# A change to a kernel

A Trainium2 kernel in raw Bass. Each change is traced through the code before it is run; then its result is given, and at the end why.

## The inputs

From the reference program:

~~~python
kernel_name = 'mk_gnn_preln_d1_gnn_r8_f166b4'
_drawn_inputs = setup_inputs
def setup_inputs(seed: int=0):
    np.random.seed(seed)
    _w = jnp.asarray
    def _rec_inputs():
        import jax
        import jax.numpy as jnp
        _gk = jax.random.key(seed)
        x = -0.000202 + 1 * jax.random.normal(jax.random.fold_in(_gk, 1), (12500, 64), jnp.float32)
        src = jax.random.randint(jax.random.fold_in(_gk, 2), (400000,), 0, 12500, jnp.int32)
        dst = jnp.minimum((12500 * jax.random.uniform(jax.random.fold_in(_gk, 3), (400000,)) ** 2.0).astype(jnp.int32), 99999)
        _o = jnp.argsort(dst, stable=True)
        src = src[_o]
        dst = dst[_o]
        edge_attr_16 = 0.000283511 + 1.00007 * jax.random.normal(jax.random.fold_in(_gk, 11), (400000, 16), jnp.float32)
        return (x, src, dst, edge_attr_16)
    x, src, dst, edge_attr_16 = _rec_inputs()
    def _L0_gnn_setup():
        import jax, jax.numpy as jnp
        import numpy as np
        N_NODES = 12500
        N_EDGES = 150000
        HIDDEN = 64
        EDGE_DIM = 16
        LN_EPS = 1e-06
        key = jax.random.key(seed)
        ks = jax.random.split(key, 10)
        node_features = jax.random.normal(ks[0], (N_NODES, HIDDEN), dtype=jnp.float32)
        edge_index = jax.random.randint(ks[1], (2, N_EDGES), 0, N_NODES, dtype=jnp.int64)
        edge_features = jax.random.normal(ks[2], (N_EDGES, EDGE_DIM), dtype=jnp.float32)
        s1 = 1.0 / np.sqrt(HIDDEN + EDGE_DIM)
        W1 = jax.random.normal(ks[3], (HIDDEN + EDGE_DIM, HIDDEN), dtype=jnp.float32) * s1
        b1 = jnp.zeros((HIDDEN,), dtype=jnp.float32)
        s2 = 1.0 / np.sqrt(HIDDEN)
        W2 = jax.random.normal(ks[4], (HIDDEN, HIDDEN), dtype=jnp.float32) * s2
        b2 = jnp.zeros((HIDDEN,), dtype=jnp.float32)
        s3 = 1.0 / np.sqrt(2 * HIDDEN)
        W3 = jax.random.normal(ks[5], (2 * HIDDEN, HIDDEN), dtype=jnp.float32) * s3
        b3 = jnp.zeros((HIDDEN,), dtype=jnp.float32)
        ln_scale = jnp.ones((HIDDEN,), dtype=jnp.float32)
        ln_bias = jnp.zeros((HIDDEN,), dtype=jnp.float32)
        return {'node_features': node_features, 'edge_features': edge_features, 'edge_index': edge_index, 'W1': W1, 'b1': b1, 'W2': W2, 'b2': b2, 'W3': W3, 'b3': b3, 'ln_scale': ln_scale, 'ln_bias': ln_bias}
    _L0_gnn_all = _L0_gnn_setup()
    _L0_gnn_in = {k: v for k, v in _L0_gnn_all.items() if k in ('W1', 'b1', 'W2', 'b2', 'W3', 'b3', 'ln_scale', 'ln_bias')}
    del _L0_gnn_all
    return {'x': x, 'src': src, 'dst': dst, 'edge_attr_16': edge_attr_16, 'L0_gnn_W1': _L0_gnn_in['W1'], 'L0_gnn_b1': _L0_gnn_in['b1'], 'L0_gnn_W2': _L0_gnn_in['W2'], 'L0_gnn_b2': _L0_gnn_in['b2'], 'L0_gnn_W3': _L0_gnn_in['W3'], 'L0_gnn_b3': _L0_gnn_in['b3'], 'L0_gnn_ln_scale': _L0_gnn_in['ln_scale'], 'L0_gnn_ln_bias': _L0_gnn_in['ln_bias']}
def setup_inputs(seed=0):
    import zlib
    import numpy as np
    out = dict(_drawn_inputs(seed))
    spreads = {'L0_gnn_b1': (0.0, 0.1),
     'L0_gnn_b2': (0.0, 0.1),
     'L0_gnn_b3': (0.0, 0.773),
     'L0_gnn_ln_scale': (1.0, 0.2),
     'L0_gnn_ln_bias': (0.0, 0.1)}
    factors = {}
    for name, (base, spread) in spreads.items():
        noise = np.random.default_rng([zlib.crc32(name.encode()), seed]).standard_normal(out[name].shape)
        drawn = base * np.exp(spread * noise) if base else spread * noise
        out[name] = jnp.asarray(drawn.astype(out[name].dtype))
    for name, factor in factors.items():
        out[name] = (out[name] * factor).astype(out[name].dtype)
    return out
~~~

## The kernel

This version passes the check below. Parts that the changes do not touch are left out, as marked.

~~~python
from contextlib import ExitStack
import concourse.bass as bass
from concourse import mybir
F32 = mybir.dt.float32
I32 = mybir.dt.int32
BF16 = mybir.dt.bfloat16
ALU = mybir.AluOpType
ACT = mybir.ActivationFunctionType
AX = mybir.AxisListType
P = 128
T = 5
SLOTS = 5
RAW = 10
# ... lines 14 to 18 left out
UNITS = 2
UPDS = 3
BANK = 512
G = 8
# ... lines 23 to 31 stand in the diff
    NCH = MAINS + SIDES
    D = KE // T
    NT = NCH * T
    MIX = SLOTS + 1
    STEPS = 2 * SLOTS
    SUPER = STEPS + 1
    DENSE = SIDES - RAW
    S = DENSE - 1
    PRE0 = MIX * RAW
    PRE = MAINS - SLOTS * RAW - STEPS * S
    SUPER0 = PRE0 + PRE
    MAIN0 = SLOTS * RAW + PRE
    FINAL = NCH - 1
    LANE = A1 * G
    PADDED = P * LANE
    PIECES = 3
    NJ = N // NP
# ... lines 49 to 55 left out
    assert SUPER0 + SUPER * S == FINAL and PRE >= STEPS and PRE % 2 == 0 and RAW == NB and NJ % (2 * BJ) == 0 and NJ % FJ == 0
    assert QS <= 8 and NCH <= 2 * BANK and PADDED >= N and G * H == BANK and HALVES[-1][1] == A1
    table = nc.dram_tensor("table", (PADDED, H), F32, kind="Internal").ap()
# ... lines 59 to 61 left out
    table_v = table[0:N, :].rearrange("(p j) h -> p (j h)", p=NP)
    lanes_v = table.rearrange("(b q) h -> b (q h)", b=P)
    PAD = (PADDED - N) * H // H
    pad_v = table[N:PADDED, :].rearrange("(p m) h -> p (m h)", p=PADDED - N)
    out_v = out.rearrange("(p j) h -> p (j h)", p=NP)
    parts = [(0, MAIN_P), (MAIN_P, NP)]
    with ExitStack() as ctx:
        def sb(name, shape, dt=F32):
            return ctx.enter_context(nc.sbuf_tensor(name, shape, dt))
        def sem(name):
            return ctx.enter_context(nc.semaphore(name))
# ... lines 73 to 75 left out
        LANES = A1 * PIECES * G * H // 2
        lanes = region[:, 0:LANES].bitcast(BF16).rearrange("p (a c n) -> p a c n", a=A1, c=PIECES)
        at = LANES
        lane_hot = []
        for lo, hi in HALVES:
            words = (hi - lo) * P // 2
            lane_hot.append(region[:, at:at + words].bitcast(BF16).rearrange("p (a e) -> p a e", e=P))
            at += words
        stage = region[:, at:at + 2 * G * H]
        key = region[:, at:at + T * P].bitcast(I32)
        picked = region[:, at + T * P:at + T * P + G * H]
        assert at + max(2 * G * H, T * P + G * H) <= 2 * NJ * H
# ... lines 88 to 113 left out
        src_all = sb("src_all", [P, (MAINS + SLOTS) * T], I32)
        side_all = sb("side_all", [P, SIDES * T], I32)
        dst_all = sb("dst_all", [P, NT], I32)
        rel = dst_all[:].bitcast(F32)
        idx = sb("idx", [P, SLOTS, T], I32)
        edge = sb("edge", [KE + 1, MIX, P])
        rows = sb("rows", [P, MIX, T * H])
        raw = sb("raw", [P, RAW * T * H])
        raw_total = sb("raw_total", [P, RAW * T])
        raw_mean = sb("raw_mean", [P, RAW * T])
        raw_var = sb("raw_var", [P, RAW * T])
        raw_std = sb("raw_std", [P, RAW * T])
        raw_rstd = sb("raw_rstd", [P, RAW * T])
        msg = sb("msg", [P, 3, T, H + 1])
        hot = sb("hot", [P, T, W])
        sums_all = sb("sums_all", [P, N + W])
# ... lines 130 to 135 left out
        span_q = sb("span_q", [Q, QS], I32)
        shift_q = sb("shift_q", [Q, QS], I32)
        count_q = sb("count_q", [Q, QS])
        lo_row = sb("lo_row", [1, NCH])
        count_row = sb("count_row", [1, NCH])
        base_tab = sb("base_tab", [1, NCH], I32)
# ... lines 142 to 147 stand in the diff
        agg_in = sums[:, 0:N].rearrange("k (p j) -> k j p", p=NP)
        raw_sq = big[:, 0:RAW * T * H // 2]
        zero_row = big[0:1, RAW * T * H // 2:RAW * T * H // 2 + NCH]
        raw_h = h_blk[:, 0, 0:T * H]
# ... lines 152 to 163 left out
        ps_edge = [bank(0), bank(1), bank(2)]
# ... lines 165 to 171 left out
        x_landed = [sem(f"x_landed{s}") for s in range(FB)]
        w_landed, dst_landed, src_landed = sem("w_landed"), sem("dst_landed"), sem("src_landed")
        first_src_landed, raw_landed = sem("first_src_landed"), sem("raw_landed")
        table_stored, r_stored, q_stored = sem("table_stored"), sem("r_stored"), sem("q_stored")
        hT_saved = [sem(f"hT_saved{s}") for s in range(2)]
        pad_zero, pad_stored = sem("pad_zero"), sem("pad_stored")
        q_back, last_q_back = sem("q_back"), sem("last_q_back")
        stage_landed, high_ready, rest_ready, middle_ready, lane_ready = (
            sem("stage_landed"), sem("high_ready"), sem("rest_ready"), sem("middle_ready"), sem("lane_ready"))
        key_landed = [sem(f"key_landed{s}") for s in range(2)]
        key_ready = [sem(f"key_ready{s}") for s in range(2)]
        low_ready, mask_ready = sem("low_ready"), sem("mask_ready")
        lane_hot_ready, burst_done, picked_ready, dense_ready, dense_z_ready = (
# ... lines 185 to 190 stand in the diff
            sem("summed"), sem("averaged"), sem("centred"), sem("squared"), sem("var_ready"), sem("std_ready"),
            sem("rstd_ready"))
        h_ready, r_ready = sem("h_ready"), sem("r_ready")
        turned, turned_copied, node_out, t_copied = (
            sem("turned"), sem("turned_copied"), sem("node_out"), sem("t_copied"))
        hT_back, q_out, q_ready = sem("hT_back"), sem("q_out"), sem("q_ready")
        wagg_ready, wagg_copied, tables_copied = sem("wagg_ready"), sem("wagg_copied"), sem("tables_copied")
        ends_ready, ends_turned, range_step, base_spread, tables_ready = (
            sem("ends_ready"), sem("ends_turned"), sem("range_step"), sem("base_spread"), sem("tables_ready"))
        idx_ready, u_ready, z_ready, msg_ready = sem("idx_ready"), sem("u_ready"), sem("z_ready"), sem("msg_ready")
        sums_zero = sem("sums_zero")
        hot_ready, rel_moved, seg_ready, sums_added, sums_whole = (
            sem("hot_ready"), sem("rel_moved"), sem("seg_ready"), sem("sums_added"), sem("sums_whole"))
        raw_summed, raw_averaged, raw_centred, raw_squared, raw_var_ready, raw_std_ready, raw_rstd_ready = (
            sem("raw_summed"), sem("raw_averaged"), sem("raw_centred"), sem("raw_squared"), sem("raw_var_ready"),
            sem("raw_std_ready"), sem("raw_rstd_ready"))
        raw_h_ready, raw_turned, raw_copied, raw_z_ready = (
            sem("raw_h_ready"), sem("raw_turned"), sem("raw_copied"), sem("raw_z_ready"))
        upd_ready, y_ready, y_squared, var2_ready, std2_ready, rstd2_ready = (
            sem("upd_ready"), sem("y_ready"), sem("y_squared"), sem("var2_ready"),
            sem("std2_ready"), sem("rstd2_ready"))
        normed, shifted, gelu_ready = sem("normed"), sem("shifted"), sem("gelu_ready")
        weights = [(w3a[0:H, :], w3[0:H, :]), (w3a[H:2 * H, :], w3[0:H, :]), (w3b[:], w3[H:2 * H, :]),
                   (w2b[:, 0:H], w2_t), (w2b[:, H:H + 1], b2.rearrange("(k a) -> k a", a=1)),
                   (w1_pair[0:H, 0:H], w1[0:H, :]), (w1_pair[H:2 * H, H:2 * H], w1[0:H, :]),
                   (w_edge[KE:KE + 1, :].rearrange("a (t h) -> a t h", t=T),
                    b1.rearrange("(a t h) -> a t h", a=1, t=1).broadcast_to([1, T, H]))]
        for t in range(T):
            weights.append((w_edge[t * D:(t + 1) * D, t * H:(t + 1) * H], w1[H:H + D, :]))
        for tile, vec in ((b3_row, b3), (scale_row, ln_scale), (bias_row, ln_bias)):
            weights.append((tile[:], vec.rearrange("(a h) -> a h", a=1).broadcast_to([NP, H])))
        W_LANDED = 16 * len(weights)
        def block_cols(b):
            return bass.ds(b * (BJ * H), BJ * H)
        def saved_cols(b):
            return bass.ds(b * (PAIRS * NP), PAIRS * NP)
        def flat_hT(s):
            return hT[:, s, :, :].rearrange("p i n -> p (i n)")
        def final_cols(i):
            return bass.ds(i * (FJ * H), FJ * H)
        def over_h(vec, n, parts_n=NP):
            return vec.rearrange("p (j a) -> p j a", a=1).broadcast_to([parts_n, n, H])
        def over_j(row, n):
            return row.rearrange("p (a h) -> p a h", a=1).broadcast_to([NP, n, H])
# ... lines 235 to 239 left out
        def super_chunk(s, p):
            return s * SUPER + SUPER0 + p
        def super_main(s, d):
            return s * STEPS + MAIN0 + d
        def ring(n):
            return n % SLOTS
        def step_at(p):
            return None if p == TURN else p - (p > TURN)
        def super_place(p):
            return 2 if p == SUPER - 1 else p % 2
# ... lines 250 to 255 stand in the diff
        BUILDS = A1 // 2
        def group_cols(g, n):
            return bass.ds(g * (G * H), n * G * H)
        FIRST_SRC = RAW * T
        block = ctx.enter_context(nc.Block())
        @block.sync
        def _(sp):
            def load_edges(n, k):
                sp.dma_start(edge[0:KE, k, :], edge_t[n]).then_inc(edge_landed[k], 16)
            def load_side_edges(m):
                sp.dma_start(edge[0:KE, SLOTS, :], side_edge_t[m]).then_inc(edge_landed[SLOTS], 16)
            sp.dma_start(side_all[:, 0:FIRST_SRC], side_t[:, 0:FIRST_SRC]).then_inc(first_src_landed, 16)
# ... lines 268 to 272 left out
                sp.dma_start(tile, source).then_inc(w_landed, 16)
            sp.dma_start(src_all[:, 0:MAINS * T], src_t).then_inc(src_landed, 16)
            sp.dma_start(side_all[:, FIRST_SRC:SIDES * T], side_t[:, FIRST_SRC:SIDES * T]).then_inc(src_landed, 16)
            sp.dma_start(dst_all[:], dst_t).then_inc(dst_landed, 16)
# ... lines 277 to 282 stand in the diff
                    sp.wait_ge(turned_copied, b + 1)
                    sp.dma_start(hT_dram[:, saved_cols(b)], flat_hT(s)).then_inc(hT_saved[s], 16)
                    sp.wait_ge(t_copied, b + 1)
                    for lo, hi in parts:
# ... lines 287 to 294 left out
            def refill(n, k, c):
                sp.wait_ge(u_ready, c + 1)
                load_edges(n + SLOTS, k)
            def refill_side(m, c):
                sp.wait_ge(u_ready, c + 1)
# ... lines 300 to 304 left out
            def load_key(b, part):
                lo, hi = KEY_PARTS[part]
                sp.dma_start(key[:, lo:hi],
                             side_row[bass.ds(b, 1), lo:hi].broadcast_to([P, hi - lo])).then_inc(key_landed[part], 16)
            def next_key(b, d):
                if d in (2 * T - 3, STEPS - 1):
                    sp.wait_ge(lane_hot_ready, b * STEPS + d + 1)
                    load_key(b + 1, d == STEPS - 1)
# ... lines 313 to 318 stand in the diff
                    if k == 2:
                        sp.wait_ge(q_ready, i + 1)
                        for lo, hi in parts:
# ... lines 322 to 340 left out
            with sp.Fori(0, BUILDS - 1) as i:
# ... lines 342 to 347 left out
            with sp.Fori(BUILDS + 1, RAW - 1) as i:
                mixed_round(i)
            mixed_round(RAW - 1, last=True)
            sp.wait_ge(raw_turned, RAW)
            for j in range(PRE):
                n = SLOTS * RAW + j
                refill(n, ring(n), PRE0 + j)
                if j >= PRE - STEPS:
# ... lines 356 to 361 stand in the diff
                    if d is None:
                        refill_side(s + RAW, super_chunk(s, p))
                        continue
                    if not last or d < SLOTS:
# ... lines 366 to 371 stand in the diff
            sp.wait_ge(burst_done, STEPS * DENSE)
            load_q(FB - 1, last_q_back)
        @block.gpsimd
        def _(pool):
            nc.gpsimd.memset(edge[:], 1.0).then_inc(filled, 1)
            nc.gpsimd.memset(w_edge[:], 0.0).then_inc(filled, 1)
# ... lines 378 to 380 left out
            nc.gpsimd.memset(src_all[:, MAINS * T:(MAINS + SLOTS) * T], 0).then_inc(filled, 1)
# ... lines 382 to 396 left out
            for r in range(RAW):
                for t in range(T):
                    tile = r * T + t
                    nc.gpsimd.indirect_dma_start(
                        out=raw[:, (r * T + t) * H:(r * T + t + 1) * H], out_offset=None, in_=x,
# ... lines 402 to 420 stand in the diff
                nc.gpsimd.dma_start(out_v[:, final_cols(i)], y_blk[i], accum_op=ALU.add).then_inc(out_stored, 16)
            pool.wait_ge(out_stored, 16 * FB)
        @block.scalar
        def _(act):
# ... lines 425 to 432 left out
            def copy_turned(i, s, first):
                act.wait_ge(turned, 2 * i + s + 1)
                if not first:
                    act.wait_ge(node_out, 2 * i + s - 1)
                    act.wait_ge(hT_saved[s], 16 * i)
                nc.scalar.copy(hT[:, s, :, :], ps_hT[s][:, 0:PAIRS, 0:NP]).then_inc(turned_copied, 1)
            def copy_products(i, s):
                act.wait_ge(node_out, 2 * i + s + 1)
                nc.scalar.copy(t_all[:, block_cols(2 * i + s)], ps_out[s][0:NP, 0:BJ * H]).then_inc(t_copied, 1)
            def node_copies(i, first, last):
                copy_turned(i, 1, first)
# ... lines 444 to 446 left out
                copy_products(i, 1)
            copy_turned(0, 0, True)
            node_copies(0, True, False)
# ... lines 450 to 455 stand in the diff
                nc.scalar.copy(idx[:, k, :], src_all[:, k * T:(k + 1) * T]).then_inc(idx_ready, 1)
            act.wait_ge(table_stored, 16 * 2 * NB)
            nc.scalar.memzero(sums_all[:, 0:PAD]).then_inc(pad_zero, 1)
            nc.scalar.memzero(sums_all[0:H + 1, PAD:N + W]).then_inc(sums_zero, 1)
            for half in range(2):
# ... lines 461 to 463 left out
                nc.scalar.activation(raw_sq, raw[:, half * (RAW * T * H // 2):(half + 1) * (RAW * T * H // 2)],
# ... lines 465 to 469 left out
            nc.scalar.copy(w_agg[:], ps_wagg[0:H + 1, 0:H]).then_inc(wagg_copied, 1)
            act.wait_ge(consts, 9)
            act.wait_ge(range_step, 2)
            nc.scalar.copy(ps_iota, iota[:]).then_inc(tables_copied, 1)
            nc.scalar.copy(ps_lane_key, lane_key[:]).then_inc(tables_copied, 1)
            nc.scalar.copy(ps_width, width[:]).then_inc(tables_copied, 1)
            def message(n, k, c, at):
                act.wait_ge(z_ready, n + 1)
                nc.scalar.activation(msg[:, at, :, 0:H], rows[:, k, :].rearrange("p (t h) -> p t h", h=H),
                                     ACT.Gelu_apprx_tanh).then_inc(msg_ready, 1)
                act.wait_ge(msg_ready, c + 1)
                nc.scalar.copy(idx[:, k, :], src_all[:, bass.ds((n + SLOTS) * T, T)]).then_inc(idx_ready, 1)
            def dense_message(b, at):
                act.wait_ge(dense_z_ready, b + 1)
                nc.scalar.activation(msg[:, at, :, 0:H], rows[:, SLOTS, :].rearrange("p (t h) -> p t h", h=H),
                                     ACT.Gelu_apprx_tanh).then_inc(msg_ready, 1)
            def turned_stage(n):
                return stage[:, 0:n * G * H].rearrange("p (a q h) -> p a h q", a=n, q=G)
            def lane_piece(i, n, piece):
                return lanes[:, bass.ds(2 * i, n), piece, :].rearrange("p a (h q) -> p a h q", q=G)
            def high_part(i, n):
                act.wait_ge(stage_landed, 16 * i + 16)
                nc.scalar.copy(lane_piece(i, n, 0), turned_stage(n)).then_inc(high_ready, 1)
            def middle_part(i, n):
                act.wait_ge(rest_ready, i + 1)
                nc.scalar.copy(lane_piece(i, n, 1), turned_stage(n)).then_inc(middle_ready, 1)
            def mixed_round(i, build=0, last=False):
# ... lines 497 to 503 left out
                whole = sum(cols == 2 * H for _, cols in RAW_PAIRS) * P
                nc.scalar.copy(raw_hT[:, 0:T // 2, :].rearrange("p q n -> p (q n)"),
                               ps_rawT[:, 0:whole]).then_inc(raw_copied, 1)
                if T % 2:
                    nc.scalar.copy(raw_hT[0:H, T // 2, :], ps_rawT[0:H, whole:whole + P]).then_inc(raw_copied, 1)
                act.wait_ge(raw_z_ready, i + 1)
                nc.scalar.activation(msg[:, place(SLOTS), :, 0:H],
                                     ps_edge[place(SLOTS)][:, 0:T * H].rearrange("p (t h) -> p t h", h=H),
                                     ACT.Gelu_apprx_tanh).then_inc(msg_ready, 1)
            with act.Fori(0, BUILDS) as i:
                mixed_round(i, 2)
            mixed_round(BUILDS, 1)
            with act.Fori(BUILDS + 1, RAW) as i:
                mixed_round(i)
# ... lines 518 to 532 stand in the diff
                nc.scalar.activation(y_blk[i], y_blk[i], ACT.Gelu_apprx_tanh).then_inc(gelu_ready, 1)
            for i in range(FB):
                act.wait_ge(y_ready, (i + 1) * UNITS)
                if i:
# ... lines 537 to 546 left out
        def _(pe):
# ... lines 548 to 555 left out
            def products(b, s, first):
                pe.wait_ge(turned_copied, b + 1)
                if not first:
# ... lines 559 to 563 left out
            def node_pair(i, first, last):
                turn(2 * i + 1, 1)
                products(2 * i, 0, first)
                if not last:
                    turn(2 * i + 2, 0)
                products(2 * i + 1, 1, first)
            turn(0, 0)
            node_pair(0, True, False)
            with pe.Fori(1, NB // 2 - 1) as i:
# ... lines 573 to 591 left out
            def edge_part(r, k, at):
                pe.wait_ge(edge_landed[k], 16 * r + 16)
                nc.tensor.matmul(ps_edge[at][:, 0:T * H], edge[:, k, :], w_edge[:], start=True,
                                 stop=True).then_inc(u_ready, 1)
            def super_edge_part(s, d, at):
                edge_part(2 * s + (MAIN0 + d) // SLOTS, ring(MAIN0 + d), at)
            def dense_edge_part(b, at):
                pe.wait_ge(edge_landed[SLOTS], 16 * b + (16 * RAW + 16))
                nc.tensor.matmul(ps_edge[at][:, 0:T * H], edge[:, SLOTS, :], w_edge[:], start=True,
                                 stop=True).then_inc(u_ready, 1)
            def raw_part(i):
# ... lines 603 to 609 left out
                nc.tensor.matmul(z[:, 0:T * H], edge[:, SLOTS, :], w_edge[:], start=True, stop=False,
                                 skip_group_check=True).then_inc(u_ready, 1)
# ... lines 612 to 621 left out
            def windows(at, c, first, end):
                with pe.Fori(first, end) as w:
                    pe.wait_ge(msg_ready, c + 1)
# ... lines 625 to 636 left out
            def burst(b, d):
                t, half = d // 2, d % 2
                lo, hi = HALVES[half]
                pe.wait_ge(lane_hot_ready, b * STEPS + d + 1)
# ... lines 641 to 648 left out
            def mixed_round(i, last=False):
                end = load_first(mixed_chunk(i, 0))
                for k in range(MIX):
# ... lines 652 to 657 left out
                    first, end = end, load_end(mixed_chunk(i, k))
# ... lines 659 to 667 left out
            for j in range(PRE):
                n = SLOTS * RAW + j + 1
                edge_part(n // SLOTS, ring(n), (j + 1) % 2)
                first, end = end, load_end(PRE0 + j)
# ... lines 672 to 674 left out
            def super_round(s, last=False):
                end = load_first(super_chunk(s, 0))
                for p in range(SUPER):
                    d = step_at(p)
                    if p + 1 == TURN:
                        dense_edge_part(s, super_place(TURN))
                    elif p + 1 < SUPER:
                        super_edge_part(s, step_at(p + 1), super_place(p + 1))
                    elif last:
                        dense_edge_part(s + 1, 0)
                    else:
                        super_edge_part(s + 1, 0, 0)
                    first, end = end, load_end(super_chunk(s, p))
                    if d is not None:
                        burst(s + 1, d)
                    windows(super_place(p), super_chunk(s, p), first, end)
# ... lines 691 to 705 left out
        def _(dve):
            def sum_x_squares(g):
                dve.wait_ge(squared, g + 1)
                nc.vector.tensor_reduce(var[:, g * FJ:(g + 1) * FJ], by_node(squares_at[g % 2]), AX.X,
                                        ALU.add).then_inc(var_ready, 1)
            for g in range(FB):
                js = slice(g * FJ, (g + 1) * FJ)
                dve.wait_ge(x_landed[g], 32)
                nc.vector.tensor_reduce(total[:, js], by_node(xr[:, final_cols(g)]), AX.X, ALU.add).then_inc(summed, 1)
# ... lines 715 to 726 left out
            def node_block(i, first):
                for s in range(2):
# ... lines 729 to 732 left out
                    nc.vector.scalar_tensor_tensor(
                        out=by_node(h_blk[0:NP, s, :]), in0=by_node(hq[0:NP, block_cols(b)]), scalar=0.0,
                        in1=over_h(rstd[:, bass.ds(b * BJ, BJ)], BJ), op0=ALU.max, op1=ALU.mult).then_inc(h_ready, 1)
                for s in range(2):
                    b = 2 * i + s
                    dve.wait_ge(h_ready, b + 1)
                    nc.vector.tensor_tensor(xr[:, block_cols(b)], xr[:, block_cols(b)], h_blk[0:NP, s, :],
                                            ALU.add).then_inc(r_ready, 1)
            node_block(0, True)
            with dve.Fori(1, NB // 2) as i:
# ... lines 743 to 745 left out
            nc.vector.tensor_reduce(lo_p[:], by_chunk, AX.X, ALU.min).then_inc(ends_ready, 1)
            nc.vector.tensor_reduce(hi_p[:], by_chunk, AX.X, ALU.max).then_inc(ends_ready, 1)
            dve.wait_ge(w_landed, W_LANDED)
            dve.wait_ge(filled, 7)
            nc.vector.tensor_reduce(wsum[:, 0:1], w3a[:], AX.X, ALU.add).then_inc(w_step, 1)
            nc.vector.tensor_reduce(wsum[0:H, 1:2], w3b[:], AX.X, ALU.add).then_inc(w_step, 1)
            nc.vector.tensor_reduce(wsum[0:NP, 2:3], b3_row[:], AX.X, ALU.add).then_inc(w_step, 1)
            dve.wait_ge(w_step, 3)
            for n, rows_n in enumerate((2 * H, H, NP)):
# ... lines 755 to 764 left out
            nc.vector.tensor_reduce(lo_q[:], ps_lo[0:Q, 0:QS, :], AX.X, ALU.min).then_inc(range_step, 1)
            nc.vector.tensor_reduce(hi_q[:], ps_hi[0:Q, 0:QS, :], AX.X, ALU.max).then_inc(range_step, 1)
# ... lines 767 to 771 left out
            nc.vector.tensor_scalar(count_q[:], shift_q[:], 1.0, None, ALU.add).then_inc(range_step, 1)
            dve.wait_ge(raw_landed, 16 * T * RAW)
            nc.vector.tensor_reduce(raw_total[:], by_node(raw[:]), AX.X, ALU.add).then_inc(raw_summed, 1)
# ... lines 775 to 777 left out
            nc.vector.tensor_tensor(by_node(raw[:]), by_node(raw[:]), over_h(raw_mean[:], RAW * T, P),
                                    ALU.subtract).then_inc(raw_centred, 1)
            def sum_raw_squares(half):
                dve.wait_ge(raw_squared, half + 1)
                nc.vector.tensor_reduce(raw_var[:, half * (RAW * T // 2):(half + 1) * (RAW * T // 2)], by_node(raw_sq),
                                        AX.X, ALU.add).then_inc(raw_var_ready, 1)
# ... lines 784 to 786 left out
            nc.vector.tensor_tensor_scan(first_tab[:, 1:NCH + 1], count_row[:], zero_row, 0.0,
                                         ALU.add, ALU.add).then_inc(tables_ready, 1)
# ... lines 789 to 804 left out
            iota_t = ps_iota.rearrange("p (a w) -> p a w", a=1).broadcast_to([P, T, W])
            def argument(r, k, c, at):
                dve.wait_ge(rows_landed[k], 16 * T * r + 16 * T)
                dve.wait_ge(u_ready, c + 1)
# ... lines 809 to 815 stand in the diff
                    ALU.is_equal).then_inc(hot_ready, 1)
            def move(rel_c, w):
                dve.wait_ge(hot_ready, w + 1)
                nc.vector.tensor_tensor(rel_c, rel_c, ps_width.broadcast_to([P, T]), ALU.subtract).then_inc(rel_moved, 1)
            def add_window(base, n, w):
                start = nc.s_assert_within(
                    base + n * W, 0, N - 1,
                    skip_runtime_bounds_check_because="the last window starts at or below the highest dst")
                window = sums[:, bass.ds(start, W)]
                dve.wait_ge(seg_ready, w + 1)
                nc.vector.tensor_tensor(window, window, ps_seg[0:H + 1, 0:W], ALU.add).then_inc(sums_added, 1)
            def load_base(c):
                return dve.value_load(base_tab[0:1, bass.ds(c, 1)], min_val=0, max_val=N - 1)
            def load_end(c):
                return dve.value_load(first_tab[0:1, bass.ds(c + 1, 1)], min_val=1, max_val=1 << 20)
            def load_first(c):
                return dve.value_load(first_tab[0:1, bass.ds(c, 1)], min_val=0, max_val=1 << 20)
            def more_windows(rel_c, first, base, end):
                with dve.If(end > first + 1):
                    with dve.Fori(first + 1, end) as w:
# ... lines 836 to 838 left out
                        add_window(base, w - first, w)
            def raw_norm(i):
                nc.vector.scalar_tensor_tensor(
                    out=by_node(raw_h), in0=by_node(raw[:, bass.ds(i * (T * H), T * H)]), scalar=0.0,
                    in1=over_h(raw_rstd[:, bass.ds(i * T, T)], T, P), op0=ALU.max,
                    op1=ALU.mult).then_inc(raw_h_ready, 1)
            def add_q(i):
                dve.wait_ge(q_out, i + 1)
                nc.vector.tensor_tensor(by_node(q_blk), by_node(ps_q[0:NP, 0:BJ * H]),
                                        over_j(b3_c[:], BJ), ALU.add).then_inc(q_ready, 1)
            def turned_stage(n):
                return stage[:, 0:n * G * H].rearrange("p (a q h) -> p a h q", a=n, q=G)
            def lane_piece(i, n, piece):
                return lanes[:, bass.ds(2 * i, n), piece, :].rearrange("p a (h q) -> p a h q", q=G)
# ... lines 853 to 865 left out
            def lane_one_hot(b, d):
# ... lines 867 to 869 left out
                wait_for(dve, burst_done, b * STEPS + d - 1)
# ... lines 871 to 875 left out
            def make_mask(b):
                nc.vector.tensor_scalar(low[:], side_all[:, bass.ds(b * T + RAW * T, T)], G - 1, None,
                                        ALU.bitwise_and).then_inc(low_ready, 1)
                dve.wait_ge(low_ready, b + 1)
                nc.vector.tensor_tensor(
# ... lines 881 to 887 stand in the diff
                picked_v = picked.rearrange("p (h a) -> p h a", a=G)
                nc.vector.tensor_tensor(
                    picked_v, ps_dense[t][:, 0:G * H].rearrange("p (h a) -> p h a", a=G),
# ... lines 891 to 900 stand in the diff
            def mixed_round(i, build=0):
                c = mixed_chunk(i, 0)
                end, next_base = load_first(c), load_base(c)
                for k in range(MIX):
                    c = mixed_chunk(i, k)
                    first, base, end = end, next_base, load_end(c)
                    rel_c = rel[:, bass.ds(c * T, T)]
                    one_hot(rel_c)
                    if k < SLOTS - 1:
                        argument(i, k + 1, c + 1, place(k + 1))
                    elif k == SLOTS:
                        argument(i + 1, 0, c + 1, 0)
                    if k < MIX - 1:
                        next_base = load_base(c + 1)
                    move(rel_c, first)
                    add_window(base, 0, first)
                    more_windows(rel_c, first, base, end)
# ... lines 918 to 925 left out
            argument(0, 0, 0, 0)
            with dve.Fori(0, BUILDS) as i:
                mixed_round(i, 2)
            mixed_round(BUILDS, 1)
            with dve.Fori(BUILDS + 1, RAW) as i:
# ... lines 931 to 936 left out
            for j in range(PRE):
                c, n, d = PRE0 + j, SLOTS * RAW + j, j - (PRE - STEPS)
                first, base, end = end, next_base, load_end(c)
                rel_c = rel[:, c * T:(c + 1) * T]
                one_hot(rel_c)
                if 0 <= d < STEPS - 1:
                    lane_one_hot(0, d + 1)
                if d == STEPS - 1:
                    shift_key(1, 0)
                    lane_one_hot(1, 0)
                if d >= 2 and d % 2 == 0:
                    pick(0, d // 2 - 1)
                argument((n + 1) // SLOTS, ring(n + 1), c + 1, (j + 1) % 2)
                next_base = load_base(c + 1)
                move(rel_c, first)
                add_window(base, 0, first)
                more_windows(rel_c, first, base, end)
            def super_round(s, last=False):
                c = super_chunk(s, 0)
                end, next_base = load_first(c), load_base(c)
                for p in range(SUPER):
                    c, d = super_chunk(s, p), step_at(p)
                    first, base, end = end, next_base, load_end(c)
                    rel_c = rel[:, bass.ds(c * T, T)]
                    one_hot(rel_c)
                    if d is None:
                        make_mask(s + 1)
                    elif d < STEPS - 1:
                        lane_one_hot(s + 1, d + 1)
                    elif not last:
# ... lines 967 to 973 stand in the diff
                        shift_key(s + 1, 1)
                    if p + 1 == TURN:
                        dense_argument(s, c + 1, super_place(TURN))
                    elif p + 1 < SUPER:
                        super_argument(s, step_at(p + 1), c + 1, super_place(p + 1))
                    elif not last:
                        super_argument(s + 1, 0, c + 1, 0)
                    if p + 1 < SUPER:
                        next_base = load_base(c + 1)
# ... lines 983 to 989 stand in the diff
                super_round(s)
            super_round(S - 1, last=True)
            first, base, end = load_first(FINAL), load_base(FINAL), load_end(FINAL)
            rel_c = rel[:, FINAL * T:(FINAL + 1) * T]
            one_hot(rel_c)
            move(rel_c, first)
            add_window(base, 0, first)
            more_windows(rel_c, first, base, end)
            windows = dve.value_load(first_tab[0:1, NCH:NCH + 1], min_val=NCH, max_val=1 << 20)
            dve.wait_ge(sums_added, windows + 1)
            dve.sem_inc(sums_whole, 1)
            def add_updates(i):
# ... lines 1002 to 1005 left out
                for u in range(UNITS):
# ... lines 1007 to 1009 left out
                    nc.vector.tensor_tensor(y, y, ps_upd[g % UPDS][0:NP, 0:UNIT * H], ALU.add).then_inc(y_ready, 1)
            def normalise(i):
# ... lines 1012 to 1019 left out
                nc.vector.tensor_tensor(y, y, over_j(bias_row[:], FJ), ALU.add).then_inc(shifted, 1)
            for i in range(FB):
                add_updates(i)
                if i:
                    normalise(i - 1)
                dve.wait_ge(y_squared, i + 1)
# ... lines 1026 to 1032 stand in the diff
    import concourse.bacc as bacc
    from concourse.bass_utils import run_bass_kernel_spmd
    x, src, dst, edge_attr = (np.asarray(a) for a in (x, src, dst, edge_attr_16))
    E, D = edge_attr.shape
    chunks = E // (T * P)
    dense = 51
    pre = chunks - RAW * (SLOTS + 1) - (dense - 1) * (2 * SLOTS + 1) - 1
    side = [(r + 1) * (SLOTS + 1) - 1 for r in range(RAW)]
# ... lines 1041 to 1050 stand in the diff
        "w3": L0_gnn_W3, "b3": L0_gnn_b3, "ln_scale": L0_gnn_ln_scale, "ln_bias": L0_gnn_ln_bias,
    }
    nc = bacc.Bacc("TRN2", target_bir_lowering=False, num_devices=1)
    arrays, args = {}, []
    for name in _INS:
# ... lines 1056 to 1059 left out
    gnn_layer(nc, *args, out)
    result = run_bass_kernel_spmd(nc, [arrays], core_ids=[0])
    return result.results[0]["out"]
~~~

## The check

Each version is built for the chip and then run in the instruction-level simulator with its race detector on. The run must end, and the outputs must be finite and agree with the reference within bounds. A version can fail by a data race, a semaphore race, a deadlock, NaN or inf, wrong values, a read of memory that it has not written, or a refusal by the build. The simulator fills memory that was never written with NaN and refuses most reads of bytes that still belong to an earlier tile. The race detector takes semaphore waits and drains, with what follows from them, as order. Queue order serves between TensorE's matmuls and transposes, except in the row-tile case below; on another engine it does not order a compute instruction's write after an earlier compute instruction's read, whatever the distance. It also counts as data races, when nothing orders them, two engines on one PSUM bank and 32-partition quadrant, reads included; two matmuls from different row tiles of one tiling mode into one bank and quadrant; and two Pool instructions in which different Q7 cores both read or both write the same 16 partitions, the cores being counted from each operand's start partition. A wait on an engine's compute instruction covers its earlier compute instructions. Most reads of SBUF or PSUM bytes last written under another tensor's name are refused, padding included.

## Change 1, to the kernel above

~~~diff
--- before.py
+++ after.py
@@ -23,9 +23,14 @@
 A1 = 13
 HALVES = [(0, 7), (7, 13)]
 TURN = 2
+SPARE = 1
+BATCHES = 8
+SP_ROWS = 80
+ACT_ROWS = P - SP_ROWS
+SP_PARTS, ACT_PARTS = 4, 2
 LN1_EPS = 1e-5
 LN2_EPS = 1e-6
-def gnn_layer(nc, x, src_t, side_t, side_row, dst_t, edge_t, side_edge_t, w1, b1, w2_t, b2, w3, b3, ln_scale, ln_bias, out):
+def gnn_layer(nc, x, src_t, side_t, side_row, far_row, dst_t, edge_t, side_edge_t, w1, b1, w2_t, b2, w3, b3, ln_scale, ln_bias, out):
     N, H = x.shape
     MAINS, KE, _ = edge_t.shape
     SIDES = side_edge_t.shape[0]
@@ -142,6 +147,8 @@
         first_tab = sb("first_tab", [1, NCH + 1], I32)
         low = sb("low", [P, T], I32)
         mask = sb("mask", [P, T, G])
+        sp_list = sb("sp_list", [1, SP_ROWS], I32)
+        act_list = sb("act_list", [1, ACT_ROWS], I32)
         lane_key = sb("lane_key", [P, A1])
         width = sb("width", [P, 1])
         big = sb("big", [P, RAW * T * H // 2 + NCH])
@@ -185,6 +192,9 @@
             sem("lane_hot_ready"), sem("burst_done"), sem("picked_ready"), sem("dense_ready"), sem("dense_z_ready"))
         edge_landed = [sem(f"edge_landed{s}") for s in range(MIX)]
         rows_landed = [sem(f"rows_landed{s}") for s in range(SLOTS)]
+        sp_list_landed, act_list_landed, part_landed = sem("sp_list_landed"), sem("act_list_landed"), sem("part_landed")
+        sp_far_landed = [sem(f"sp_far_landed{i}") for i in range(SP_PARTS)]
+        act_far_landed = [sem(f"act_far_landed{i}") for i in range(ACT_PARTS)]
         ranges_landed, out_stored = sem("ranges_landed"), sem("out_stored")
         filled, consts, w_step, w_scaled = sem("filled"), sem("consts"), sem("w_step"), sem("w_scaled")
         summed, averaged, centred, squared, var_ready, std_ready, rstd_ready = (
@@ -250,6 +260,12 @@
         def wait_for(engine, semaphore, value):
             if not isinstance(value, int) or value > 0:
                 engine.wait_ge(semaphore, value)
+        FAR = bass.ds((T - 1) * H, H)
+        def row_values(engine, rows_list, i, n):
+            _, found = nc.values_load_multi_w_load_instructions(
+                rows_list[0:1, i * n:(i + 1) * n], engines=bass.OrderedEngineSet([engine]), min_val=0, max_val=N - 1,
+                skip_runtime_bounds_check_because="src names a node")
+            return found
         KEY_PARTS = [(0, (T - 1) * P), ((T - 1) * P, T * P)]
         def place(k):
             return 2 if k == SLOTS - 1 else k % 2
@@ -277,6 +293,7 @@
             for k in range(SLOTS):
                 load_edges(k, k)
             load_side_edges(0)
+            sp.dma_start(sp_list[:], far_row[0:1, 0:SP_ROWS]).then_inc(sp_list_landed, 16)
             with sp.Fori(0, NB // 2) as i:
                 for s in range(2):
                     b = 2 * i + s
@@ -313,6 +330,20 @@
             def load_q(i, landed):
                 for lo, hi in parts:
                     sp.dma_start(y_blk[i][lo:hi, :], q_dram[lo:hi, final_cols(i)]).then_inc(landed, 16)
+            def load_list(b):
+                sp.dma_start(sp_list[:], far_row[bass.ds(b, 1), 0:SP_ROWS]).then_inc(sp_list_landed, 16)
+            def fetch_rows(b, i, first=False):
+                n = SP_ROWS // BATCHES
+                if i == 0:
+                    sp.wait_ge(sp_list_landed, 16 * b + 16)
+                    if not first:
+                        sp.wait_ge(msg_ready, super_chunk(b - 1, TURN) + 1)
+                for j, row in enumerate(row_values(mybir.EngineType.SP, sp_list, i, n)):
+                    e = i * n + j
+                    sp.dma_start(rows[e:e + 1, SLOTS, FAR], table[bass.ds(row, 1), :]).then_inc(
+                        sp_far_landed[i * SP_PARTS // BATCHES], 16)
+                if i == BATCHES - 1:
+                    load_list(b + 1)
             def mixed_round(i, build=0, last=False):
                 for k in range(SLOTS):
                     refill(i * SLOTS + k, k, mixed_chunk(i, k))
@@ -356,6 +387,8 @@
                     next_key(0, j - (PRE - STEPS))
                 if j % 2 == 0 and j // 2 < FB - 1:
                     load_q(j // 2, q_back)
+                if 2 <= j < 2 + BATCHES:
+                    fetch_rows(0, j - 2, first=True)
             def super_round(s, last=False):
                 for p in range(SUPER):
                     d = step_at(p)
@@ -366,6 +399,8 @@
                         refill(super_main(s, d), ring(MAIN0 + d), super_chunk(s, p))
                     if not last:
                         next_key(s + 1, d)
+                    if not last and p > TURN:
+                        fetch_rows(s + 1, p - TURN - 1)
             with sp.Fori(0, S - 1) as s:
                 super_round(s)
             super_round(S - 1, last=True)
@@ -402,19 +437,26 @@
                         in_offset=bass.IndirectOffsetOnAxis(ap=side_all[:, tile:tile + 1], axis=0),
                     ).then_inc(raw_landed, 16)
             pool.wait_ge(table_stored, 16 * 2 * NB)
-            def gather(n, k):
+            def gather(n, k, tiles, landed):
                 pool.wait_ge(idx_ready, n + 1)
                 pool.nop(nofuse=True)
-                for t in range(T):
+                for t in range(tiles):
                     nc.gpsimd.indirect_dma_start(
                         out=rows[:, k, t * H:(t + 1) * H], out_offset=None, in_=table[0:N, :],
                         in_offset=bass.IndirectOffsetOnAxis(ap=idx[:, k, t:t + 1], axis=0),
-                    ).then_inc(rows_landed[k], 16)
-            with pool.Fori(0, MAINS // SLOTS) as i:
+                    ).then_inc(landed, 16)
+            with pool.Fori(0, RAW) as i:
                 for k in range(SLOTS):
-                    gather(i * SLOTS + k, k)
-            for k in range(MAINS % SLOTS):
-                gather(MAINS - MAINS % SLOTS + k, k)
+                    gather(i * SLOTS + k, k, T, rows_landed[k])
+            for n in range(RAW * SLOTS, MAIN0):
+                gather(n, ring(n), T, rows_landed[ring(n)])
+            with pool.Fori(0, S) as i:
+                for d in range(STEPS):
+                    k = ring(MAIN0 + d)
+                    if d == SPARE:
+                        gather(super_main(i, d), k, T - 1, part_landed)
+                    else:
+                        gather(super_main(i, d), k, T, rows_landed[k])
             pool.wait_ge(r_stored, 32)
             for i in range(FB):
                 pool.wait_ge(gelu_ready, i + 1)
@@ -450,6 +492,21 @@
             with act.Fori(1, NB // 2 - 1) as i:
                 node_copies(i, False, False)
             node_copies(NB // 2 - 1, False, True)
+            def load_list(b):
+                nc.scalar.dma_start(act_list[:], far_row[bass.ds(b, 1), SP_ROWS:P]).then_inc(act_list_landed, 16)
+            def fetch_rows(b, i, first=False):
+                n = ACT_ROWS // BATCHES
+                if i == 0:
+                    act.wait_ge(act_list_landed, 16 * b + 16)
+                    if not first:
+                        act.wait_ge(msg_ready, super_chunk(b - 1, TURN) + 1)
+                for j, row in enumerate(row_values(mybir.EngineType.Activation, act_list, i, n)):
+                    e = SP_ROWS + i * n + j
+                    nc.scalar.dma_start(rows[e:e + 1, SLOTS, FAR], table[bass.ds(row, 1), :]).then_inc(
+                        act_far_landed[i * ACT_PARTS // BATCHES], 16)
+                if i == BATCHES - 1:
+                    load_list(b + 1)
+            nc.scalar.dma_start(act_list[:], far_row[0:1, SP_ROWS:P]).then_inc(act_list_landed, 16)
             act.wait_ge(src_landed, 32)
             act.wait_ge(filled, 6)
             for k in range(SLOTS):
@@ -518,15 +575,20 @@
             for j in range(PRE):
                 n = SLOTS * RAW + j
                 message(n, ring(n), PRE0 + j, j % 2)
-            def super_round(s):
+                if 2 <= j < 2 + BATCHES:
+                    fetch_rows(0, j - 2, first=True)
+            def super_round(s, last=False):
                 for p in range(SUPER):
                     d = step_at(p)
                     if d is None:
                         dense_message(s, super_place(p))
                     else:
                         message(super_main(s, d), ring(MAIN0 + d), super_chunk(s, p), super_place(p))
-            with act.Fori(0, S) as s:
+                    if not last and p > TURN:
+                        fetch_rows(s + 1, p - TURN - 1)
+            with act.Fori(0, S - 1) as s:
                 super_round(s)
+            super_round(S - 1, last=True)
             dense_message(S, 0)
             def gelu(i):
                 act.wait_ge(shifted, i + 1)
@@ -809,7 +871,15 @@
                 nc.vector.tensor_tensor(rows[:, k, :], rows[:, k, :], ps_edge[at][:, 0:T * H],
                                         ALU.add).then_inc(z_ready, 1)
             def super_argument(s, d, c, at):
-                argument(2 * s + (MAIN0 + d) // SLOTS, ring(MAIN0 + d), c, at)
+                k, r = ring(MAIN0 + d), 2 * s + (MAIN0 + d) // SLOTS
+                if d != SPARE:
+                    argument(r - (s + 1) if k == ring(MAIN0 + SPARE) and d > SPARE else r, k, c, at)
+                    return
+                dve.wait_ge(part_landed, 16 * (T - 1) * s + 16 * (T - 1))
+                dve.wait_ge(dense_ready, s * T + T)
+                dve.wait_ge(u_ready, c + 1)
+                nc.vector.tensor_tensor(rows[:, k, :], rows[:, k, :], ps_edge[at][:, 0:T * H],
+                                        ALU.add).then_inc(z_ready, 1)
             def one_hot(rel_c):
                 nc.vector.tensor_tensor(
                     hot[:], rel_c.rearrange("p (t a) -> p t a", a=1).broadcast_to([P, T, W]), iota_t,
@@ -881,7 +951,7 @@
                     mask[:], low[:].rearrange("p (t a) -> p t a", a=1).broadcast_to([P, T, G]),
                     ps_iota[:, 0:G].rearrange("p (t a) -> p t a", t=1).broadcast_to([P, T, G]),
                     ALU.is_equal).then_inc(mask_ready, 1)
-            def pick(b, t):
+            def pick(b, t, k=SLOTS):
                 dve.wait_ge(burst_done, b * STEPS + 2 * t + 2)
                 dve.wait_ge(mask_ready, b + 1)
                 wait_for(dve, dense_ready, b * T + t)
@@ -891,10 +961,15 @@
                     mask[:, t, :].rearrange("p (h a) -> p h a", h=1).broadcast_to([P, H, G]),
                     ALU.mult).then_inc(picked_ready, 1)
                 dve.wait_ge(picked_ready, b * T + t + 1)
-                nc.vector.tensor_reduce(rows[:, SLOTS, t * H:(t + 1) * H], picked_v, AX.X,
+                nc.vector.tensor_reduce(rows[:, k, t * H:(t + 1) * H], picked_v, AX.X,
                                         ALU.add).then_inc(dense_ready, 1)
-            def dense_argument(b, c, at):
+            def dense_argument(b, c, at, far=True):
                 dve.wait_ge(dense_ready, b * T + T)
+                if far:
+                    for landed in sp_far_landed:
+                        dve.wait_ge(landed, b * (16 * SP_ROWS // SP_PARTS) + 16 * SP_ROWS // SP_PARTS)
+                    for landed in act_far_landed:
+                        dve.wait_ge(landed, b * (16 * ACT_ROWS // ACT_PARTS) + 16 * ACT_ROWS // ACT_PARTS)
                 dve.wait_ge(u_ready, c + 1)
                 nc.vector.tensor_tensor(rows[:, SLOTS, :], rows[:, SLOTS, :], ps_edge[at][:, 0:T * H],
                                         ALU.add).then_inc(dense_z_ready, 1)
@@ -967,7 +1042,7 @@
                         shift_key(s + 2, 0)
                         lane_one_hot(s + 2, 0)
                     if d == 0:
-                        pick(s, T - 1)
+                        pick(s, T - 1, ring(MAIN0 + SPARE))
                     elif d is not None and d % 2 == 0:
                         pick(s + 1, d // 2 - 1)
                     if d == 3:
@@ -983,7 +1058,7 @@
                     move(rel_c, first)
                     if last and p + 1 == SUPER:
                         pick(s + 1, T - 1)
-                        dense_argument(s + 1, FINAL, 0)
+                        dense_argument(s + 1, FINAL, 0, far=False)
                     add_window(base, 0, first)
                     more_windows(rel_c, first, base, end)
             with dve.Fori(0, S - 1) as s:
@@ -1026,7 +1101,7 @@
                 nc.vector.tensor_reduce(var[:, i * FJ:(i + 1) * FJ], by_node(sq[:]), AX.X,
                                         ALU.add).then_inc(var2_ready, 1)
             normalise(FB - 1)
-_INS = ["x", "src_t", "side_t", "side_row", "dst_t", "edge_t", "side_edge_t", "w1", "b1", "w2_t", "b2", "w3", "b3", "ln_scale", "ln_bias"]
+_INS = ["x", "src_t", "side_t", "side_row", "far_row", "dst_t", "edge_t", "side_edge_t", "w1", "b1", "w2_t", "b2", "w3", "b3", "ln_scale", "ln_bias"]
 def kernel(x, src, dst, edge_attr_16, L0_gnn_W1, L0_gnn_b1, L0_gnn_W2, L0_gnn_b2, L0_gnn_W3, L0_gnn_b3,
            L0_gnn_ln_scale, L0_gnn_ln_bias):
     import numpy as np
@@ -1041,10 +1116,14 @@
     side += [RAW * (SLOTS + 1) + pre + b * (2 * SLOTS + 1) + TURN for b in range(dense - 1)] + [chunks - 1]
     main = [c for c in range(chunks) if c not in set(side)]
     src_c = src.reshape(chunks, T * P)
+    side_c = src_c[side].copy()
+    spare = [RAW * (SLOTS + 1) + pre + b * (2 * SLOTS + 1) + SPARE for b in range(dense - 1)]
+    side_c[RAW:-1, (T - 1) * P:T * P] = src_c[spare][:, (T - 1) * P:T * P]
     edge_c = edge_attr.reshape(chunks, T, P, D).transpose(0, 1, 3, 2).reshape(chunks, T * D, P)
     laid = {
         "x": x,
-        "src_t": src_c[main].reshape(-1, P).T, "side_t": src_c[side].reshape(-1, P).T, "side_row": src_c[side[RAW:]],
+        "src_t": src_c[main].reshape(-1, P).T, "side_t": side_c.reshape(-1, P).T, "side_row": side_c[RAW:],
+        "far_row": src_c[side[RAW:]][:, (T - 1) * P:T * P],
         "dst_t": dst.reshape(E // P, P).T,
         "edge_t": edge_c[main], "side_edge_t": edge_c[side],
         "w1": L0_gnn_W1, "b1": L0_gnn_b1, "w2_t": np.asarray(L0_gnn_W2).T, "b2": L0_gnn_b2,
~~~

### Trace

1. Hunks in order.
- Constants: SPARE=1, BATCHES=8, SP_ROWS=80, ACT_ROWS=48, SP_PARTS=4, ACT_PARTS=2; new argument `far_row`.
- New SBUF `sp_list` [1,80] and `act_list` [1,48], I32.
- Nine new semaphores: two list, `part_landed`, four SP far, two ACT far.
- `FAR` is columns 256:320; `row_values` loads registers.
- SP: first list load, `load_list`, `fetch_rows`, called in PRE for j=2..9 and in super rounds for p>TURN.
- Pool: `gather` takes a tile count and a semaphore; its loops are split.
- ACT: the same list and fetch, with its last super round peeled.
- DVE: `super_argument` special for d=1; `pick` takes a slot; `dense_argument` takes `far`; last-tile pick goes to slot `ring(MAIN0 + SPARE)`.
- Host: `side_c` has the last tile replaced by the spare chunk's; `far_row` is added.

2. Sizes. 400000/640 = 625 chunks; pre = 625-60-550-1 = 14. SIDES=61, MAINS=564, S=50, MAIN0=64, SUPER0=74, FINAL=624. `ring(64)`=4 and `ring(65)`=0. `step_at`: p=0,1 give d=0,1; p=2 gives None; p=3..10 give d=2..9. The host's `spare` uses offset 1 from 74+11b, which is p=1, d=1. It lies before TURN, so p and d agree.

3. Host arrays. `side_c[RAW:-1, ...]` has 61-10-1 = 50 rows and `spare` has 50. `side_row`=`side_c[RAW:]` has 51 rows, and `side_t` carries the same tiles, so key and mask describe the same sources. `far_row` is 51x128 with the true last-tile sources of the side chunks. Block 50 keeps its own last tile, matching `far=False` and the final `pick(s + 1, T - 1)` into SLOTS. The swap is consistent.

4. Pool coverage. Fori 10x5 gives n=0..49; the range gives 50..63; Fori 50x10 gives `i * STEPS + MAIN0 + d`=64..563. All 564 appear in order. The idx counts do not change, because `message` still copies once per main.

5. Does `rows_landed[0]` still count correctly? Full gathers in slot 0 before the super rounds are n=0,5,..,60: 13. In round s, d=1 puts 64 on `part_landed` and d=6 puts 80 on `rows_landed[0]`. For d=6 the code has r=2s+14 minus (s+1)=s+13, so it waits 80(s+13)+80. At s=0 that is the 14th full gather; s=25 the 39th; s=49 the 63rd. Total 13+50=63. Other slots keep r. The `part_landed` wait is 64s+64: 64, 1664, 3200. Each later gather follows the previous message through idx, so no increment of a next use can meet an earlier wait.

6. Slot 0, tile 4 is now written by `pick(s, T-1, 0)` at p=0. Could ACT still be reading the previous occupant? That is n=60+10s: j=10 of PRE, or d=6 (p=7) of the previous round. DVE has since run that chunk's `add_window`, which waits `seg_ready`, and PE windows wait `pe.wait_ge(msg_ready, c + 1)`. The read is finished. The gather for n=65+10s writes tiles 0..3 only. The add then waits `part_landed`, `dense_ready` s*T+T and `u_ready`. The pick is placed before `super_argument(s, 1)` in the p=0 body, so this wait is reachable. The following full gather (d=6) waits for an idx copy that follows the spare's message.

7. Far counts. SP: 10 rows per batch, `i * 4 // 8` gives 0,0,1,1,2,2,3,3, so 20 rows or 320 per part; DVE waits 320b+320. ACT: 6 rows per batch, `i * 2 // 8` gives four batches each, 24 rows or 384; DVE waits 384b+384. Last, b=49: 16000 and 19200. Partitions: SP 0..79, ACT 80+6i+j=80..127. All 128 rows are written before the `dense_argument` read. Several DMAs share a semaphore, but each wait is for the full total; by the Trainium skill's DMA page only a DMA's full 16 means that its data landed.

8. Reuse of rows[:, SLOTS, FAR]. For b=s+1, batch 0 at p=3 waits `msg_ready` of `super_chunk(s, TURN)`+1, hence the dense message has read it; DVE's far waits precede that message, so new increments cannot meet an old wait. Batches 1..7 follow on the same issuing engine. b=0 has no such wait, but printed mixed rounds use `raw_h` and `ps_edge` for the side chunk, and the first writer of this slot is the fetch. In the final round nobody fetches; the pick for block 50 writes FAR after DVE has passed p=2's windows, so after dense_message(49).

9. Is SP ordered behind its table writes? In PRE, `refill` waits `u_ready` 60+j+1. PE's earlier windows waited messages, whose rows came through DVE from gathers issued after `pool.wait_ge(table_stored, 16 * 2 * NB)`. The chain covers every table row. ACT waits `table_stored` itself. Rows lie in 0..N-1, apart from the pad rows.

10. Deadlock? SP in round s at p=3 waits a message at p=2. That needs dense_argument(s), whose far rows were issued in round s-1 (or PRE), and bursts whose keys were loaded in round s-1. ACT's wait at p=3 is on its own already issued message. `fetch_rows` follows `next_key`, whose `lane_hot_ready` needs nothing from the fetch of the same round. No cycle.

11. The list buffers. Landing: `wait_ge(sp_list_landed, 16 * b + 16)`; one load is in flight at a time, since list b+1 is issued after that wait. Bound: b=49 loads row 50 of 51. The first ACT list is loaded before its wait. Overwrite: batch 7 loads registers from elements 70..79, issues ten DMAs whose addresses are those registers, then `load_list(b + 1)` overwrites the list. No semaphore stands between read and overwrite. Is this a data race? The ten row DMAs in front cannot form their source addresses until the loads have returned values, so on the machine the reads are over before the list DMA is issued. Whether the detector credits a register load as complete is not shown by printed lines, and the check's remark about a write after an earlier read on a non-TensorE engine makes this the weak spot. The same holds for `act_list`, with six loads.

12. Legality. Row DMAs are 256 B, fp32 to fp32, from SP and ACT, plain copies; no cast or accumulate, so HWDGE is allowed. Each destination is one partition reached through dim 0. Growth is 512 B per partition, small. Ten live registers on SP are modest; the loader's own limits are not printed. The nine added semaphores are small beside the 256 on the core, of which some are reserved.

13. Weighing. Counts, slot reuse, the host permutation and the bounds all close. The riskiest new access is the list DMA over a list just read into registers; it is closed by the ten `table[bass.ds(row, 1), :]` DMAs that consume those registers before it. The other delicate write, `pick` into slot 0, closes by the `seg_ready` chain. The forecast is a pass, with a data race on the list buffers as the remaining risk.

Verdict before the run: it passes the check (chance of passing: 69 in 100).

### Result

The version failed with a semaphore race.

~~~text
SemaphoreRace: The program ends on core 0 but no engine of the core is ordered after these semaphore increments. Wait for each on core 0 before the program ends (a plain Pool drain also waits for Pool's own DMAs):
  semaphore $146 sp_list_landed: SP (I-1748) (incremented it to 816)
  semaphore $147 act_list_landed: Activation (I-3767) (incremented it to 816)
~~~

## Trying a fix

The message says that no engine is ordered after the increments that bring `sp_list_landed` and `act_list_landed` to 816, which is 51 loads of 16. SP (I-1748) issues the first kind, Activation (I-3767) the second. In the change, list 0 is loaded up front, and batch 7 of each `fetch_rows(b, i)` calls `load_list(b + 1)`. With b = 0..49 that makes lists 0..50, hence 51 loads. Only batch 0 waits, for `16 * b + 16`, at most 800 at b = 49. List 50 is never fetched from, so its landing has no wait. A repair must order each last load before the end. A wait for `16 * DENSE` (DENSE = 51) on each issuing engine does so; dropping that load could mean peeling another round.

~~~diff
--- before.py
+++ after.py
@@ -405,4 +405,5 @@
                 super_round(s)
             super_round(S - 1, last=True)
+            sp.wait_ge(sp_list_landed, 16 * DENSE)
             sp.wait_ge(burst_done, STEPS * DENSE)
             load_q(FB - 1, last_q_back)
@@ -590,4 +591,5 @@
                 super_round(s)
             super_round(S - 1, last=True)
+            act.wait_ge(act_list_landed, 16 * DENSE)
             dense_message(S, 0)
             def gelu(i):
~~~

Both waits ask for 816, exactly what the 51 loads give, and stand after the last load in their engine's program, so they can neither starve nor close a cycle. `part_landed` at 3200 and the far semaphores at 16000 and 19200 are already waited for in full. No memory or semaphore is added. The remaining risk is a wrong value that is compared only after the program ends. Chance of passing: 90 in 100.

The patched version ran through, but was refused by a rule of the check.

~~~text
negative_wait: it waits on a semaphore against a negative constant, or a register that may be negative, for which a chip waits for ever: leave such a wait out: ['DVE_tmp_9287']
loaded_wait: it waits on a semaphore against a value that is loaded from memory and that nothing bounds; a chip waits for ever on a negative one: load it with value_load(min_val=, max_val=), which asserts them, or wait against max(value, 0): ['DVE_tmp_9287']
~~~

### A second try, on top of the first

The run shows the first fault gone: the lists now have their waits, and a second fault shows. Both lines of the message name `DVE_tmp_9287`, a wait value on DVE; neither names a semaphore. The only new DVE wait value with a subtraction of the loop register is `r - (s + 1)` in `super_argument`, used by `argument` for d = 6. There r is 2s + 14, so the value is s + 13 and the wait is 80s + 1120. Bounded term by term over s = 0..48, 14 - (48 + 1) is -35, hence likely a register that may be negative; that the line about a loaded value has the same source is likely too. The other new counts on DVE, 64s + 64, 5s + 5, 320b + 320 and 384b + 384, only add. A repair can form s + 13 without subtracting a register.

~~~diff
--- before.py
+++ after.py
@@ -876,5 +876,6 @@
                 k, r = ring(MAIN0 + d), 2 * s + (MAIN0 + d) // SLOTS
                 if d != SPARE:
-                    argument(r - (s + 1) if k == ring(MAIN0 + SPARE) and d > SPARE else r, k, c, at)
+                    later = s + ((MAIN0 + d) // SLOTS - 1)
+                    argument(later if k == ring(MAIN0 + SPARE) and d > SPARE else r, k, c, at)
                     return
                 dve.wait_ge(part_landed, 16 * (T - 1) * s + 16 * (T - 1))
~~~

The brackets fold 14 - 1 to 13 while the kernel is built, so the wait rests on s + 13, whose parts are never negative. The count is unchanged: 1120 at s = 0 and 5040 at s = 49, the 14th and 63rd full gathers of slot 0. No wait is loosened. The remaining risk is that the named register belongs to another DVE wait, since the message gives no line. Chance of passing: 88 in 100.

The patched version passed the check.

The run confirms that the list loads are ordered and that no wait is refused any more; that the named DVE register came from `super_argument` was a likelihood, which the pass bears out. The added waits cure the semaphore race. The second patch leaves the wait at the same count, so it only gives the check a bound that it accepts. Nothing of the change is given up; the patched version was not run on a chip.

## Why change 1 failed

The check asks that every DMA's semaphore increment be ordered before the program ends, even that of a load nobody reads. Before the change `not last` kept the final super round from loading a key or an edge block without a reader. The second rule asks that a wait value be provably non-negative: here the right value `r - (s + 1)`, formed by subtracting the loop register, did not show that.

On a chip the unread list bytes would not matter, and the loads are issued a whole super round before the final phase, so only the checker is likely to object (not run).

The trace in hindsight. Step 11 had the deciding fact, "b=49 loads row 50 of 51", and tested it only as a bound on `far_row`, not as a load without a wait. Step 7 did the needed comparison of total with last wait for the far semaphores; step 13's closing of the "Counts" extended it to the list semaphores without counting them.

Step 11's named risk, the overwrite of a list just read into registers, did not show: the patched version still has no semaphore wait between those reads and `load_list(b + 1)`, and it passed.

Step 5's arithmetic was right, s+13 at d=6. It simplified the formula by hand and did not ask whether the check could bound the subtraction as written.

Step 10 places the key loads a round too late. `next_key(s + 1, d)` in round s calls `load_key(b + 1, d == STEPS - 1)` with b = s + 1, so the keys of block s are loaded in round s-2, or before the super rounds, and not in round s-1. Its finding of no cycle is not affected.

To carry over. When a change adds a prefetch inside a loop, compare its semaphore's total increments with the highest value any engine waits for, since the last prefetch may have no consumer. Write a wait count so that the check can bound it at zero or above: as a sum of non-negative terms, or, as the message offers, against `max(value, 0)`; a value loaded from memory can be bounded by `value_load(min_val=, max_val=)`.
